# A change to a kernel

A Trainium2 kernel in Tile. Each change is traced through the code before it is run; then its result is given, and at the end why.

## The inputs

From the reference program:

~~~python
kernel_name = 'mk_flamingo_gated_d2_seqx_r4_c6ae40'
~~~

The reference program's inputs, by name, type and shape:

~~~text
x: float32 [16, 128, 512]
ctx_512: float32 [16, 128, 128]
g_xattn: float32 [2]
g_ffn: float32 [2]
L0_xattn_Wq: float32 [2048, 512]
L0_xattn_w_kc_q: float32 [16, 128, 384]
L0_xattn_w_kc_kv: float32 [16, 128, 128]
L0_xattn_W_qr: float32 [16, 384, 64]
L0_xattn_W_kr: float32 [16, 128, 64]
L0_xattn_Wo: float32 [512, 2048]
L0_ffn_Wr: float32 [512, 8]
L0_ffn_br: float32 [8]
L0_ffn_W1: float32 [512, 2048]
L0_ffn_b1: float32 [2048]
L0_ffn_W2: float32 [2048, 512]
L0_ffn_b2: float32 [512]
L0_ffn_A1: float32 [8, 16, 512]
L0_ffn_B1: float32 [8, 2048, 16]
L0_ffn_A2: float32 [8, 16, 2048]
L0_ffn_B2: float32 [8, 512, 16]
L1_xattn_Wq: float32 [512, 512]
L1_xattn_Wkv_expand: float32 [1024, 128]
L1_xattn_Wout: float32 [512, 512]
L1_ffn_U: float32 [8, 512, 64]
L1_ffn_V: float32 [8, 64, 512]
L1_ffn_W1: float32 [512, 512]
L1_ffn_b1: float32 [512]
L1_ffn_W2: float32 [512, 8]
L1_ffn_b2: float32 [8]
~~~

## The kernel

This version passes the check below. Parts that the changes do not touch are left out, as marked.

~~~python
from contextlib import ExitStack
import concourse.bass as bass
import concourse.tile as tile
from concourse import mybir
from concourse.bass import ts
from concourse.masks import make_causal_mask, make_identity
from concourse._compat import with_exitstack
F32 = mybir.dt.float32
AF = mybir.ActivationFunctionType
ALU = mybir.AluOpType
AX = mybir.AxisListType
PSUM = bass.MemoryType.PSUM
P = 128
NB = 16
D = 512
ND = D // P
GB = 4
NG = NB // GB
GT = GB * P
H = 16
NPAIR = H // 2
R = 64
QC = 3
FF = 2048
NF = FF // P
E = 8
ER = 16
LORA_SCALE = 2.0
HD = 32
K2 = 8
BK = 32
NK = P // BK
AHEAD = 2
R2 = 64
EPS = 1e-5
MASKED = -3.4028234663852886e38
# ... lines 37 to 46 left out
):
    nc = tc.nc
    const = ctx.enter_context(tc.tile_pool(name="const", bufs=1))
    xp = ctx.enter_context(tc.tile_pool(name="xp", bufs=1))
    wp = ctx.enter_context(tc.tile_pool(name="wp", bufs=1))
    lnp = ctx.enter_context(tc.tile_pool(name="lnp", bufs=2))
    ps_mm = ctx.enter_context(tc.tile_pool(name="ps_mm", bufs=4, space=PSUM))
    ps_tr = ctx.enter_context(tc.tile_pool(name="ps_tr", bufs=2, space=PSUM))
    ps_acc = ctx.enter_context(tc.tile_pool(name="ps_acc", bufs=2, space=PSUM))
    def mm_tile(name):
        return ps_mm.tile([P, 512], F32, tag="mm", name=name)
    def tr_tile(name):
        return ps_tr.tile([P, 512], F32, tag="tr", name=name)
    def acc_tile(name):
        return ps_acc.tile([P, 512], F32, tag="acc", name=name)
    flip = [0]
    def evacuate(dst, src):
        flip[0] ^= 1
        if flip[0]:
            nc.vector.tensor_copy(dst, src)
        else:
            nc.scalar.copy(dst, src)
    ident = const.tile([P, P], F32, name="ident")
    make_identity(nc, ident)
    mv1 = const.tile([P, NB, 2], F32, name="mv1")
    rstd1 = const.tile([P, NB], F32, name="rstd1")
    eps_t = const.tile([P, 1], F32, name="eps_t")
    nc.gpsimd.memset(eps_t, EPS)
    order = const.tile([P, E], F32, name="order")
    for e in range(E):
        nc.gpsimd.memset(order[:, e : e + 1], float(E - e))
    xt = []
    for b in range(NB):
        t = xp.tile([P, D], F32, tag=f"x{b}", name=f"x{b}")
        xt.append(t)
    gates = const.tile([P, 4], F32, name="gates")
    gate_x = [gates[:, i : i + 1] for i in range(2)]
    gate_f = [gates[:, 2 + i : 3 + i] for i in range(2)]
    cos_sb = const.tile([P, P], F32, name="cos_sb")
    sin_sb = const.tile([P, P], F32, name="sin_sb")
    wkr_sb = wp.tile([P, H * R], F32, tag="w4", name="wkr_sb")
    fq = wp.tile([P, ND, H * R], F32, tag="w16", name="fq")
    fo = wp.tile([P, H, D], F32, tag="w32a", name="fo")
    wr_sb = const.tile([P, ND, E], F32, name="wr_sb")
    br_sb = const.tile([P, E], F32, name="br_sb")
    bias1_sb = const.tile([P, NF], F32, name="bias1_sb")
    bias2_sb = const.tile([P, D], F32, name="bias2_sb")
    mw2_sb = const.tile([P, ND, K2], F32, name="mw2_sb")
    mb1_sb = const.tile([P, ND], F32, name="mb1_sb")
    mb2_sb = const.tile([P, K2], F32, name="mb2_sb")
    def layernorm_T(layer, g):
        n = f"{layer}_{g}"
        xnT = lnp.tile([P, ND, GT], F32, tag="xnT", name=f"xnT_{n}", bufs=1)
        mv = lnp.tile([P, GB, 2], F32, tag="mv", name=f"mv_{n}")
        for i in range(GB):
            st = lnp.tile([P, 6], F32, tag="st", name=f"st_{n}_{i}")
            nc.vector.bn_stats(st, xt[g * GB + i])
            nc.vector.bn_aggr(mv[:, i, :], st)
        rstd = lnp.tile([P, GB], F32, tag="rstd", name=f"rstd_{n}")
        nc.scalar.activation(rstd, mv[:, :, 1], AF.Sqrt, bias=eps_t)
        nc.vector.reciprocal(rstd, rstd)
        for i in range(GB):
            xn = lnp.tile([P, D], F32, tag="xn", name=f"xn_{n}_{i}")
            nc.vector.tensor_scalar(
                xn, xt[g * GB + i], mv[:, i, 0:1], rstd[:, i : i + 1],
                ALU.subtract, ALU.mult,
            )
            tr = tr_tile(f"xtr_{n}_{i}")
            for c in range(ND):
                nc.tensor.transpose(tr[:, ts(c, P)], xn[:, ts(c, P)], ident)
            evacuate(xnT[:, :, ts(i, P)], tr.rearrange("p (c t) -> p c t", t=P))
        return xnT
    ordered = [False]
    def matmul(*args, **kw):
        ins = nc.tensor.matmul(*args, **kw)
        if ordered[0]:
            tc.keep_in_program_order(ins)
    def transpose(*args):
        ins = nc.tensor.transpose(*args)
        if ordered[0]:
            tc.keep_in_program_order(ins)
    def send(dst, src):
        ins = nc.sync.dma_start(out=dst, in_=src)
        if ordered[0]:
            tc.keep_in_program_order(ins)
    def residual(b, ps, gate):
        nc.vector.scalar_tensor_tensor(xt[b], ps, gate, xt[b], ALU.mult, ALU.add)
    def exp_normalised(small, src, dst, n):
        nmx = small.tile([P, 4], F32, tag="nmx", name=f"nmx_{n}")
# ... lines 136 to 138 left out
        den = small.tile([P, 4], F32, tag="den", name=f"den_{n}")
        for i in range(4):
            nc.scalar.activation(
                dst[:, ts(i, P)], src[:, ts(i, P)], AF.Exp,
                bias=nmx[:, i : i + 1], accum_out=den[:, i : i + 1],
            )
        rden = small.tile([P, 4], F32, tag="rden", name=f"rden_{n}")
        nc.vector.reciprocal(rden, den)
        d3 = dst.rearrange("p (i l) -> p i l", l=P)
        nc.gpsimd.tensor_tensor(
            d3, d3, rden.unsqueeze(2).to_broadcast([P, 4, P]), ALU.mult
        )
    with tc.tile_pool(name="a0", bufs=2) as ap, tc.tile_pool(name="a0s", bufs=3) as sp:
        def load_kv(g):
            kv = ap.tile([P, GB, P], F32, tag="kv", name=f"kv_{g}", bufs=1)
            send(kv, kvc[g * GB : (g + 1) * GB].rearrange("b l d -> l b d"))
            return kv
        def rope(g, kv):
            kvr = ap.tile([P, GB, P], F32, tag="kvr", name=f"kvr_{g}")
            rot = ap.tile([P, GB, P], F32, tag="e", name=f"rot_{g}", bufs=3)
            half = P // 2
            cos_b = cos_sb.unsqueeze(1).to_broadcast([P, GB, P])
            nc.gpsimd.tensor_tensor(kvr, kv, cos_b, ALU.mult)
            for lo, hi in ((0, half), (half, 0)):
                nc.gpsimd.tensor_tensor(
                    rot[:, :, lo : lo + half], kv[:, :, hi : hi + half],
                    sin_sb[:, lo : lo + half].unsqueeze(1).to_broadcast([P, GB, half]),
                    ALU.mult,
                )
            nc.gpsimd.tensor_tensor(
                kvr[:, :, :half], kvr[:, :, :half], rot[:, :, :half], ALU.subtract
            )
            nc.gpsimd.tensor_tensor(
                kvr[:, :, half:], kvr[:, :, half:], rot[:, :, half:], ALU.add
            )
            return kvr
        def key(g, p, kvT):
            k_ps = tr_tile(f"k_ps{g}_{p}")
            matmul(k_ps, wkr_sb[:, ts(p, P)], kvT, start=True, stop=True)
            k_p = ap.tile([P, GT], F32, tag=f"k{p}", name=f"k_{g}_{p}", bufs=1)
            evacuate(k_p, k_ps)
            return k_p
        def query(g, p, xnT):
            q_ps = tr_tile(f"q_ps{g}_{p}")
            for c in range(ND):
                matmul(
                    q_ps, fq[:, c, ts(p, P)], xnT[:, c, :],
                    start=(c == 0), stop=(c == ND - 1),
                )
            q_p = ap.tile([P, GT], F32, tag=f"q{p}", name=f"q_{g}_{p}", bufs=1)
            evacuate(q_p, q_ps)
            return q_p
        kvr_0 = kvT_0 = xnT_0 = None
        k_0, q_0 = [], []
        right_pools = ExitStack()
        op = right_pools.enter_context(tc.tile_pool(name="foldo", bufs=4, side="right"))
        with tc.tile_pool(name="fold", bufs=3, side="right") as fp:
            loaded = []
            def load_pair(p):
                wq_p = fp.tile([P, 2, D], F32, tag="wq", name=f"wq_{p}")
                wcq_p = fp.tile([P, 2, QC, P], F32, tag="wcq", name=f"wcq_{p}")
                wqr_p = fp.tile([P, 2, QC, R], F32, tag="wqr", name=f"wqr_{p}")
                hs = slice(2 * p, 2 * p + 2)
                nc.sync.dma_start(
                    out=wcq_p, in_=wcqT[hs].rearrange("h (p c) k -> p h c k", c=QC)
                )
                nc.sync.dma_start(
                    out=wqr_p, in_=wqr[hs].rearrange("h (p c) r -> p h c r", c=QC)
                )
                nc.sync.dma_start(
                    out=wq_p,
                    in_=wq[2 * p * P : (2 * p + 2) * P, :].rearrange("(h p) d -> p h d", p=P),
                )
                loaded.append((wq_p, wcq_p, wqr_p))
            load_pair(0)
            kv_0 = load_kv(0)
            nc.scalar.dma_start(out=cos_sb, in_=cos_t)
            nc.scalar.dma_start(out=sin_sb, in_=sin_t)
            for b in range(GB):
                nc.scalar.dma_start(out=xt[b], in_=x[b])
            nc.scalar.dma_start(out=wkr_sb, in_=wkr)
            nc.scalar.dma_start(out=gates[:, 0:2], in_=g_x.partition_broadcast(P))
            nc.scalar.dma_start(out=gates[:, 2:4], in_=g_f.partition_broadcast(P))
            nc.scalar.activation(gates, gates, AF.Tanh)
            def fold_first(p):
                _, wcq_p, wqr_p = loaded[p]
                m_sb = fp.tile([P, 2, R], F32, tag="m", name=f"m_{p}")
                for j in range(2):
                    m_ps = mm_tile(f"m_ps{p}_{j}")
                    for c in range(QC):
                        nc.tensor.matmul(
                            m_ps[:, : 2 * R], wcq_p[:, j, c, :], wqr_p[:, :, c, :],
                            start=(c == 0), stop=(c == QC - 1),
                        )
                    nc.vector.tensor_copy(m_sb[:, j, :], m_ps[:, ts(j, R)])
                return m_sb
            def fold_second(p, m_sb):
                wq_p = loaded[p][0]
                for j in range(2):
                    f_ps = mm_tile(f"f_ps{p}_{j}")
                    for c in range(ND):
                        nc.tensor.matmul(
                            f_ps[:, ts(c, P)], wq_p[:, j, ts(c, P)], m_sb,
                            start=True, stop=True,
                        )
                    nc.scalar.copy(
                        fq[:, :, ts(2 * p + j, R)],
                        f_ps.rearrange("p (c r) -> p c r", r=P)[:, :, ts(j, R)],
                    )
            for p in range(1, 3):
                load_pair(p)
            m_next = fold_first(0)
            kvr_0 = rope(0, kv_0)
            tr = tr_tile("kvtr_0")
            for i in range(GB):
                nc.tensor.transpose(tr[:, ts(i, P)], kvr_0[:, i, :], ident)
            kvT_0 = ap.tile([P, GT], F32, tag="kvT", name="kvT_0", bufs=1)
            evacuate(kvT_0, tr)
            for p in range(NPAIR):
                m_now = m_next
                if p + 3 < NPAIR:
                    load_pair(p + 3)
                if p + 1 < NPAIR:
                    m_next = fold_first(p + 1)
                fold_second(p, m_now)
                k_0.append(key(0, p, kvT_0))
                if p == 0:
                    xnT_0 = layernorm_T("a0", 0)
                q_0.append(query(0, p, xnT_0))
        for b in range(GB, NB):
            nc.scalar.dma_start(out=xt[b], in_=x[b])
        rp = right_pools.enter_context(tc.tile_pool(name="a0r", bufs=2, side="right"))
        def load_outward(p):
            wckv_p = op.tile([P, 2, P], F32, tag="wckv", name=f"wckv_{p}")
            send(wckv_p, wckv[2 * p : 2 * p + 2].rearrange("h k d -> k h d"))
            wo_p = op.tile([P, 2, D], F32, tag="wo", name=f"wo_{p}")
            send(
                wo_p,
                woT[2 * p * P : (2 * p + 2) * P, :].rearrange("(h p) d -> p h d", p=P),
            )
            return wckv_p, wo_p
        def fold_outward(p, wckv_p, wo_p):
            for j in range(2):
                o_ps = tr_tile(f"o_ps{p}_{j}")
                matmul(o_ps, wckv_p[:, j, :], wo_p[:, j, :], start=True, stop=True)
                evacuate(fo[:, 2 * p + j, :], o_ps)
        outward = [load_outward(p) for p in range(4)]
        for t, src in (
            (wr_sb, f_wr.rearrange("(c p) e -> p c e", p=P)),
            (br_sb, f_br.partition_broadcast(P)),
            (bias1_sb, f_b1.rearrange("(c p) -> p c", p=P)),
            (bias2_sb, f_b2.partition_broadcast(P)),
            (mw2_sb, m_w2.rearrange("(c p) e -> p c e", p=P)),
            (mb1_sb, m_b1.rearrange("(c p) -> p c", p=P)),
            (mb2_sb, m_b2.partition_broadcast(P)),
        ):
            nc.sync.dma_start(out=t, in_=src)
        def deviations(g):
            mv = lnp.tile([P, GB, 2], F32, tag="mv", name=f"mv_a0_{g}")
            for i in range(GB):
                st = lnp.tile([P, 6], F32, tag="st", name=f"st_a0_{g}_{i}")
                tc.keep_in_program_order(nc.vector.bn_stats(st, xt[g * GB + i]))
                nc.vector.bn_aggr(mv[:, i, :], st)
            rstd = lnp.tile([P, GB], F32, tag="rstd", name=f"rstd_a0_{g}")
            nc.scalar.activation(rstd, mv[:, :, 1], AF.Sqrt, bias=eps_t)
            nc.vector.reciprocal(rstd, rstd)
            xnT = lnp.tile([P, ND, GT], F32, tag="xnT", name=f"xnT_a0_{g}", bufs=1)
            normal[g] = xnT, mv, rstd
        def normalise(g, i):
            xnT, mv, rstd = normal[g]
            xn = xns[g, i] = lnp.tile([P, D], F32, tag="xn", name=f"xn_a0_{g}_{i}")
            nc.vector.tensor_scalar(
                xn, xt[g * GB + i], mv[:, i, 0:1], rstd[:, i : i + 1],
                ALU.subtract, ALU.mult,
            )
        def turn(g, i):
            xnT = normal[g][0]
            xn = xns.pop((g, i))
            tr = acc_tile(f"xtr_a0_{g}_{i}")
            for c in range(ND):
                transpose(tr[:, ts(c, P)], xn[:, ts(c, P)], ident)
            evacuate(xnT[:, :, ts(i, P)], tr.rearrange("p (c t) -> p c t", t=P))
        xns = {}
        def latents(g):
            tr = acc_tile(f"kvtr_{g}")
            for i in range(GB):
                transpose(tr[:, ts(i, P)], roped[g][:, i, :], ident)
            kvT = ap.tile([P, GT], F32, tag="kvT", name=f"kvT_{g}", bufs=1)
            evacuate(kvT, tr)
            roped[g] = roped[g], kvT
        roped, normal = {0: (kvr_0, kvT_0)}, {}
        k_r, q_r = {0: k_0}, {0: q_0}
        ebs, eTs, cxs = {}, {}, {}
        def score(b):
            g, i = divmod(b, GB)
            scores = [mm_tile(f"s_ps{b}_{t}") for t in range(4)]
            for p in range(NPAIR):
                for j in range(2):
                    rows = slice(j * R, (j + 1) * R)
                    matmul(
                        scores[p // 4 * 2 + j][:, ts(p % 4, P)],
                        q_r[g][p][rows, ts(i, P)], k_r[g][p][rows, ts(i, P)],
                        start=True, stop=True,
                    )
            eb = rp.tile([P, H, P], F32, tag="eb", name=f"eb_{b}")
            eTs[b] = rp.tile([P, H, P], F32, tag="eT", name=f"eT_{b}")
            for t in range(4):
                e = ap.tile([P, 4 * P], F32, tag="e", name=f"e_{b}_{t}", bufs=3)
                exp_normalised(sp, scores[t], e, f"a0_{b}_{t}")
                nc.vector.transpose(
                    eb[:, 4 * t : 4 * t + 4, :], e.rearrange("p (n l) -> p n l", l=P)
                )
            ebs[b] = eb
        def carry(b):
            for q in range(NK):
                for k in range(NK):
                    send(eTs[b][ts(k, BK), :, ts(q, BK)], ebs[b][ts(q, BK), :, ts(k, BK)])
        def gather(b):
            g, i = divmod(b, GB)
            cxs[b] = []
            for t in range(4):
                c_ps = tr_tile(f"c_ps{b}_{t}")
                matmul(
                    c_ps, roped[g][0][:, i, :],
                    eTs[b][:, 4 * t : 4 * t + 4, :].rearrange("p n q -> p (n q)"),
                    start=True, stop=True,
                )
                c_sb = ap.tile([P, 4 * P], F32, tag=f"c{t}", name=f"c_{b}_{t}", bufs=1)
                evacuate(c_sb, c_ps)
                cxs[b].append(c_sb)
        def project(b):
            y_ps = acc_tile(f"y_ps{b}")
            for t in range(4):
                for n in range(4):
                    h = 8 * (t // 2) + 2 * n + t % 2
                    matmul(
                        y_ps, cxs[b][t][:, ts(n, P)], fo[:, h, :],
                        start=(t == 0 and n == 0), stop=(t == 3 and n == 3),
                    )
            residual(b, y_ps, gate_x[0])
        def keys_and_queries(g, pairs):
            for p in pairs:
                k_r[g].append(key(g, p, roped[g][1]))
                q_r[g].append(query(g, p, normal[g][0]))
        def load_quarters(u):
            q = op.tile([P, 4, 2, P], F32, tag="wo", name=f"quarters_{u}")
            if u < NF // 2:
                near, far = ts(u, P), ts(u + NF // 2, P)
                for n, (half, cols) in enumerate(((0, near), (1, near), (1, far), (0, far))):
                    rows = slice(half * 2 * P, (half + 1) * 2 * P)
                    send(q[:, n], f_w1[rows, cols].rearrange("(c p) f -> p c f", p=P))
            else:
                for n in range(2):
                    rows = slice((u - NF // 2 + n * NF // 2) * P, (u - NF // 2 + n * NF // 2 + 1) * P)
                    send(
                        q[:, 2 * n : 2 * n + 2],
                        f_w2[rows].rearrange("p (h c f) -> p h c f", h=2, c=2),
                    )
            sums = op.tile([P, 4, 2, P], F32, tag="wo", name=f"sums_{u}")
            return q, sums
        def sum_quarters(u, q, sums):
            a, b, c, d = [q[:, n] for n in range(4)]
            if u < NF // 2:
                parts = ((d, c, ALU.add), (sums[:, 0], a, ALU.subtract),
                         (a, d, ALU.subtract), (b, sums[:, 1], ALU.subtract))
            else:
                parts = ((b, a, ALU.subtract), (d, sums[:, 0], ALU.subtract),
                         (d, b, ALU.subtract), (c, sums[:, 1], ALU.subtract))
            for n, (x0, x1, what) in enumerate(parts):
                nc.gpsimd.tensor_tensor(sums[:, n], x0, x1, what)
        def keep_quarters(u, q, sums):
            if u < NF // 2:
                send(w1_kept[u][:, :3], q[:, :3])
                send(w1_kept[u][:, 3:], sums)
            else:
                c = u - NF // 2
                flat = sums.rearrange("p n c f -> p n (c f)")
                for n in range(4):
                    send(w2_kept[n][:, c, :], flat[:, n])
        wd = ctx.enter_context(tc.tile_pool(name="wd", bufs=1, space=bass.MemoryType.DRAM))
        w1_kept = [wd.tile([P, 7, 2, P], F32, name=f"w1_{u}") for u in range(NF // 2)]
        w2_kept = [wd.tile([P, NF // 2, D // 2], F32, name=f"w2_{n}") for n in range(4)]
        quarters = []
        def combine_next():
            t = len(quarters)
            quarters.append(load_quarters(t) if t < NF else None)
            if 1 <= t <= NF:
                sum_quarters(t - 1, *quarters[t - 1])
            if 2 <= t <= NF + 1:
                keep_quarters(t - 2, *quarters[t - 2])
        def load_up(g, m):
            w = ups[g, m] = ring1[:, m % 2, : 7 * 2 * P].rearrange(
                "p (n c f) -> p n c f", n=7, c=2
            )
            send(w, w1_kept[m])
        ups = {}
        ordered[0] = True
        score(0)
        for p in range(NPAIR):
            fold_outward(p, *outward[p])
            if p + 4 < NPAIR:
                outward.append(load_outward(p + 4))
            if p == 3:
                kv_next = load_kv(1)
                score(1)
                carry(0)
                roped[1] = rope(1, kv_next)
                deviations(1)
                for i in range(2):
                    normalise(1, i)
        latents(1)
        for i in range(GB):
            turn(1, i)
            if i + 2 < GB:
                normalise(1, i + 2)
        for s in range(NB + AHEAD):
            b = s - AHEAD
            g = s // GB + 1
            if b >= 0:
                gather(b)
            if g < NG and g > 1 and s % GB == 2:
                latents(g)
            if g < NG and g > 1 and s % GB >= 2:
                for i in range(2):
                    turn(g, s % GB * 2 - 4 + i)
            if AHEAD <= s < NB:
                score(s)
            if s == NB + AHEAD - 1:
                right_pools.close()
                wf_pool = tc.tile_pool(name="wf", bufs=1, side="right")
                wf = wf_pool.__enter__()
                a1_sb = wf.tile([P, ND, E * ER], F32, name="a1_sb")
                b1_sb = wf.tile([P, FF], F32, name="b1_sb")
                a2_sb = wf.tile([P, NF, E * ER], F32, name="a2_sb")
                b2_sb = wf.tile([P, D], F32, name="b2_sb")
                send(a1_sb, f_a1T.rearrange("(c p) r -> p c r", p=P))
                ring1 = wp.tile([P, 2, FF], F32, tag="w16", name="ring1")
                for m in range(2):
                    load_up(0, m)
                send(b1_sb, f_b1T)
                send(a2_sb, f_a2T.rearrange("(c p) r -> p c r", p=P))
                send(b2_sb, f_b2T)
            if b >= 0:
                project(b)
            if 0 < s < NB:
                carry(s)
            for _ in range(0 if s < AHEAD else 2 if s % GB < 2 else 1):
                combine_next()
            if g < NG and (g > 1 or s % GB == 3):
                if s % GB in (1, 2):
                    if s % GB == 1:
                        roped[g] = rope(g, kv_next)
                        deviations(g)
                    for i in range(2):
                        normalise(g, s % GB * 2 - 2 + i)
                elif s % GB == 0:
                    kv_next = load_kv(g)
                elif s % GB == 3:
                    k_r[g], q_r[g] = [], []
                    keys_and_queries(g, range(NPAIR))
    half = GT // 2
    lo, hi = slice(0, half), slice(half, GT)
    pool0 = ExitStack()
    fp = pool0.enter_context(tc.tile_pool(name="f0", bufs=1))
    tp = pool0.enter_context(tc.tile_pool(name="f0t", bufs=8))
    sp = pool0.enter_context(tc.tile_pool(name="f0s", bufs=1))
    ring2 = wp.tile([P, 4, NF // 2, D // 2], F32, tag="w32a", name="ring2")
    s3 = ring2[:, 3]
    b2_d = fp.tile([P, D // 2], F32, name="b2_d")
    nc.vector.tensor_tensor(b2_d, b2_sb[:, : D // 2], b2_sb[:, D // 2 :], ALU.subtract)
    downs = []
    def load_down():
        n = len(downs)
        if n == 7 * NG:
            return
        w = ring2[:, n % 3]
        downs.append(w)
        near, far = f_w2[: FF // 2], f_w2[FF // 2 :]
        src = (
# ... lines 518 to 523 left out
    for _ in range(3):
# ... lines 525 to 527 left out
    def measure(g):
        q = Group()
        q.g = g
        q.mv = lnp.tile([P, GB, 2], F32, tag="mv", name=f"mv_f0_{g}")
        for i in range(GB):
            st = lnp.tile([P, 6], F32, tag="st", name=f"st_f0_{g}_{i}")
            nc.vector.bn_stats(st, xt[g * GB + i])
            nc.vector.bn_aggr(q.mv[:, i, :], st)
        q.rstd = lnp.tile([P, GB], F32, tag="rstd", name=f"rstd_f0_{g}")
        nc.scalar.activation(q.rstd, q.mv[:, :, 1], AF.Sqrt, bias=eps_t)
        nc.vector.reciprocal(q.rstd, q.rstd)
        return q
    def standardise(q, part):
        g = q.g
        if part == 0:
            q.xnT = lnp.tile([P, ND, GT], F32, tag="xnT", name=f"xnT_f0_{g}", bufs=1)
        for i in range(2 * part, 2 * part + 2):
            xn = lnp.tile([P, D], F32, tag="xn", name=f"xn_f0_{g}_{i}")
            nc.vector.tensor_scalar(
                xn, xt[g * GB + i], q.mv[:, i, 0:1], q.rstd[:, i : i + 1],
                ALU.subtract, ALU.mult,
            )
            tr = tr_tile(f"xtr_f0_{g}_{i}")
            for c in range(ND):
                transpose(tr[:, ts(c, P)], xn[:, ts(c, P)], ident)
            evacuate(q.xnT[:, :, ts(i, P)], tr.rearrange("p (c t) -> p c t", t=P))
    def moments1(b):
        st = lnp.tile([P, 6], F32, tag="st", name=f"st_a1_{b}")
        nc.vector.bn_stats(st, xt[b])
        nc.vector.bn_aggr(mv1[:, b, :], st)
    def deviations1(bs):
        nc.scalar.activation(rstd1[:, bs], mv1[:, bs, 1], AF.Sqrt, bias=eps_t)
        nc.vector.reciprocal(rstd1[:, bs], rstd1[:, bs])
    def tokens1(b, dst):
        xn = lnp.tile([P, D], F32, tag="xn", name=f"xn_a1_{b}")
        nc.vector.tensor_scalar(
            xn, xt[b], mv1[:, b, 0:1], rstd1[:, b : b + 1], ALU.subtract, ALU.mult
        )
        tr = tr_tile(f"xtr_a1_{b}")
        for c in range(ND):
            transpose(tr[:, ts(c, P)], xn[:, ts(c, P)], ident)
        evacuate(dst[:, :, ts(b % GB, P)], tr.rearrange("p (c t) -> p c t", t=P))
    def route(q):
        g, xnT = q.g, q.xnT
        r_ps = mm_tile(f"r_ps{g}")
        for i in range(GB):
            for c in range(ND):
                matmul(
                    r_ps[:, ts(i, E)], xnT[:, c, ts(i, P)], wr_sb[:, c, :],
                    start=(c == 0), stop=(c == ND - 1),
                )
        def small(name, w=E):
            shape = [P, GB, w] if w > 1 else [P, GB]
            return sp.tile(shape, F32, tag=name, name=f"{name}_{g}")
        def per_token(v):
            return v.unsqueeze(2).to_broadcast([P, GB, E])
# ... lines 584 to 589 left out
        nc.vector.tensor_reduce(top, pr, AX.X, ALU.max)
        nc.vector.tensor_tensor(pr, pr, per_token(top), ALU.subtract)
        nc.scalar.activation(pr, pr, AF.Exp)
        tot = small("tot", 1)
        nc.vector.tensor_reduce(tot, pr, AX.X, ALU.add)
        nc.vector.reciprocal(tot, tot)
        nc.vector.tensor_tensor(pr, pr, per_token(tot), ALU.mult)
        w_k, sel_k = [], []
        for k in range(2):
# ... lines 599 to 602 left out
            nc.vector.tensor_tensor(
                sel, sel, order.unsqueeze(1).to_broadcast([P, GB, E]), ALU.mult
            )
            first = small(f"first{k}", 1)
            nc.vector.tensor_reduce(first, sel, AX.X, ALU.max)
            nc.vector.tensor_tensor(sel, sel, per_token(first), ALU.is_equal)
            if k == 0:
                nc.vector.scalar_tensor_tensor(pr, sel, -4.0, pr, ALU.mult, ALU.add)
            w_k.append(w)
            sel_k.append(sel)
        q.ratio, q.first, q.both = small("ratio", 1), small("gw0", 1), small("gws", 1)
        nc.vector.reciprocal(q.ratio, w_k[0])
        nc.vector.tensor_tensor(q.ratio, q.ratio, w_k[1], ALU.mult)
        nc.vector.tensor_tensor(q.both, w_k[0], w_k[1], ALU.add)
        nc.vector.tensor_scalar(q.both, q.both, gate_f[0], None, ALU.mult)
        nc.vector.tensor_scalar(q.first, w_k[0], gate_f[0], None, ALU.mult)
        q.sel = sel_k
    def spread(q):
        g = q.g
        q.selT = []
        for what in range(3):
            wide = tp.tile([P, GB * E, ER], F32, tag="t", name=f"wide_{g}_{what}")
            if what < 2:
# ... lines 626 to 628 left out
                )
            else:
                nc.gpsimd.tensor_copy(
                    wide.rearrange("p (i e) r -> p i (e r)", e=E),
# ... lines 633 to 636 left out
            for i in range(GB):
                transpose(tr[:, ts(i, P)], wide[:, i, :], ident)
            t = fp.tile([P, GT], F32, tag=f"selT{what}", name=f"selT_{g}_{what}")
            evacuate(t, tr)
            q.selT.append(t)
        q.ratioT = q.selT[2]
        t_ps = tr_tile(f"t_ps{g}")
        for c in range(ND):
            matmul(
                t_ps, a1_sb[:, c, :], q.xnT[:, c, :], start=(c == 0), stop=(c == ND - 1)
            )
        q.t1 = []
        for k in range(2):
            t = fp.tile([P, GT], F32, tag=f"t1_{k}", name=f"t1_{g}_{k}")
            nc.vector.scalar_tensor_tensor(
                t, t_ps, LORA_SCALE, q.selT[k], ALU.mult, ALU.mult
            )
            q.t1.append(t)
    def quarter_tokens(q):
        g, xnT = q.g, q.xnT
        b11, b12 = xnT[:, :2, lo], xnT[:, :2, hi]
        b21, b22 = xnT[:, 2:, lo], xnT[:, 2:, hi]
        t_1, t_2, t_3, t_4 = [
            fp.tile([P, 2, half], F32, tag=f"T{n}", name=f"T{n}_{g}") for n in range(4)
        ]
        nc.vector.tensor_tensor(t_1, b12, b11, ALU.subtract)
        nc.vector.tensor_tensor(t_2, b22, t_1, ALU.subtract)
        nc.gpsimd.tensor_tensor(t_3, b22, b12, ALU.subtract)
        nc.vector.tensor_tensor(t_4, b21, t_2, ALU.subtract)
        q.rhs = [b11, b21, t_4, t_1, t_2, t_3, b22]
    def up_pair(q, m):
        g = q.g
        w = ups.pop((g, m))
        far = m + NF // 2
        bias, bias_f = bias1_sb[:, m : m + 1], bias1_sb[:, far : far + 1]
        ps = [tr_tile(f"hs_ps{g}_{m}_{n}") for n in range(2)]
        ps += [mm_tile(f"ht_ps{g}_{m}_{n}") for n in range(2)]
        def product(bank, cols, n):
            dst = ps[bank][:, cols]
            for c in range(2):
                matmul(dst, w[:, n, c, :], q.rhs[n][:, c, :], start=c == 0, stop=c == 1)
            return dst
        def part(name):
            return fp.tile([P, half], F32, tag=name, name=f"{name}_{g}_{m}", bufs=2)
        def biased_sum(dst, product, bias, other):
            nc.vector.scalar_tensor_tensor(dst, product, bias, other, ALU.add, ALU.add)
        base = tp.tile([P, GT], F32, tag="t", name=f"base_{g}_{m}")
        base_f = tp.tile([P, GT], F32, tag="t", name=f"base_{g}_{far}")
        p1, u2, u3, u4 = part("p1"), part("u2"), part("u3"), part("u4")
        nc.scalar.copy(p1, product(0, lo, 0))
        biased_sum(base[:, lo], product(1, lo, 1), bias, p1)
        nc.vector.tensor_tensor(u2, product(2, lo, 4), p1, ALU.add)
        nc.vector.tensor_tensor(u3, product(0, hi, 5), u2, ALU.add)
        p5 = product(1, hi, 3)
        nc.vector.tensor_tensor(u4, p5, u2, ALU.add)
        biased_sum(base_f[:, hi], p5, bias_f, u3)
        biased_sum(base[:, hi], product(2, hi, 6), bias, u4)
        biased_sum(base_f[:, lo], product(3, lo, 2), bias_f, u3)
        if m + 2 < NF // 2:
            load_up(g, m + 2)
        elif g + 1 < NG:
            load_up(g + 1, m + 2 - NF // 2)
        return base, base_f
    def adapt_pair(q, m, bases):
        g = q.g
        if m == 0:
            q.near = fp.tile([P, NF // 2, 2, half], F32, tag="near", name=f"near_{g}")
            q.far = fp.tile([P, NF // 2, 2, half], F32, tag="far", name=f"far_{g}")
            q.s2 = fp.tile([P, NF // 2, half], F32, tag="s2", name=f"s2_{g}")
        acts = []
        for j, base in enumerate(bases):
            f = m + j * NF // 2
            second = tp.tile([P, GT], F32, tag="t", name=f"a_{g}_{f}")
            for k, a in ((1, second), (0, base)):
# ... lines 711 to 713 left out
                nc.scalar.activation(a, a, AF.Gelu_apprx_tanh)
            nc.vector.tensor_tensor(second, second, q.ratioT, ALU.mult)
            mix = (q.near, q.far)[j][:, m].rearrange("p h t -> p (h t)")
            nc.gpsimd.tensor_tensor(mix, base, second, ALU.add)
            acts.append((f, (base, second)))
        a11, a21, a22 = q.near[:, m, 0], q.near[:, m, 1], q.far[:, m, 1]
        nc.gpsimd.tensor_tensor(s3[:, m], a11, a21, ALU.subtract)
        nc.gpsimd.tensor_tensor(a21, a21, a22, ALU.add)
        nc.gpsimd.tensor_tensor(q.s2[:, m], a21, a11, ALU.subtract)
        return acts
    def adapt(q, m, acts):
        if m == 0:
            q.t2_ps = [acc_tile(f"t2_ps{q.g}_{k}") for k in range(2)]
        for f, act in acts:
            for k in range(2):
                matmul(
                    q.t2_ps[k], a2_sb[:, f, :], act[k],
                    start=(f == 0), stop=(f == NF - 1),
                )
    def second_ranks(q):
        g = q.g
        t2 = []
        for k in range(2):
            t = tp.tile([P, GT], F32, tag="t", name=f"t2_{g}_{k}")
            nc.vector.scalar_tensor_tensor(
                t, q.t2_ps[k], LORA_SCALE, q.selT[k], ALU.mult, ALU.mult
            )
            t2.append(t)
        nc.vector.tensor_tensor(t2[0], t2[0], t2[1], ALU.add)
        q.t2 = t2[0]
    def down(q, n):
# ... lines 745 to 751 left out
        for i in range(2):
            dst = y_ps[:, ts(i, half)]
            for c in range(NF // 2):
                matmul(
                    dst, a[:, c, ts(i, P)], w[:, c, :],
                    start=(c == 0), stop=(c == NF // 2 - 1 and extra is None),
                )
            if extra is not None:
                t = 2 * extra[0] + i
                matmul(dst, q.t2[:, ts(t, P)], extra[1], start=False, stop=True)
        if n == 2:
            a12 = q.far[:, :, 0]
            nc.gpsimd.tensor_tensor(a12, a12, q.s2, ALU.subtract)
        targets = (
            ((0, lo), (0, hi), (1, lo), (1, hi)), ((0, hi), (1, lo), (1, hi)), ((0, lo),),
            ((1, lo), (1, hi)), ((0, hi), (1, hi)), ((0, hi),), ((1, lo),),
        )[n]
        for i in range(2):
            for h, cols in targets:
                t = 2 * h + i
                dst = xt[g * GB + t][:, cols]
                nc.vector.scalar_tensor_tensor(
                    dst, y_ps[:, ts(i, half)], q.first[:, t : t + 1], dst,
                    ALU.mult, ALU.add,
                )
        load_down()
    def bias_out(q):
        for i in range(GB):
            b = q.g * GB + i
            nc.vector.scalar_tensor_tensor(
                xt[b], bias2_sb, q.both[:, i : i + 1], xt[b], ALU.mult, ALU.add
            )
    q = measure(0)
# ... lines 785 to 788 left out
    for g in range(NG):
        held = None
        for m in range(NF // 2):
            bases = up_pair(q, m)
            if g == 0 and m == 0:
                spread(q)
            if held is not None:
                adapt(q, m - 1, held)
            held = adapt_pair(q, m, bases)
            if g > 0 and m == 3:
                for b in range((g - 1) * GB, g * GB):
                    moments1(b)
        last = g == NG - 1
        if last:
            deviations1(slice(0, g * GB))
        else:
            nxt = measure(g + 1)
        down(q, 0)
# ... lines 807 to 809 left out
        for n in range(1, 7):
            down(q, n)
            if last:
                if n == 1:
                    xa_0 = lnp.tile([P, ND, GT], F32, tag="xnT", name="xnT_a1_0", bufs=1)
# ... lines 815 to 829 left out
    aqo_sb = wp.tile([P, 2 * ND, D], F32, tag="w16", name="aqo_sb")
    nc.sync.dma_start(out=aqo_sb[:, :ND, :], in_=a_wqT.rearrange("(c p) d -> p c d", p=P))
    nc.sync.dma_start(out=aqo_sb[:, ND:, :], in_=a_woT.rearrange("(c p) d -> p c d", p=P))
    akv_sb = wp.tile([P, 2 * D], F32, tag="w4", name="akv_sb")
    nc.sync.dma_start(out=akv_sb, in_=a_wkvT)
    wf_pool.__exit__(None, None, None)
    wm = ctx.enter_context(tc.tile_pool(name="wm", bufs=1, side="right"))
    mw_sb = wm.tile([P, 3 * ND, D], F32, name="mw_sb")
    for i, w in enumerate((m_w1, m_vT, m_uT)):
        nc.sync.dma_start(
            out=mw_sb[:, i * ND : (i + 1) * ND, :], in_=w.rearrange("(c p) d -> p c d", p=P)
        )
    scratch = wp.tile([P, 2 + AHEAD, H, P], F32, tag="w32a", name="scratch")
    nc.gpsimd.memset(scratch[:, :AHEAD], 0.0)
    with tc.tile_pool(name="l1", bufs=2) as ap, tc.tile_pool(name="l1s", bufs=3) as sp:
        scale = 1.0 / float(HD) ** 0.5
        causal = sp.tile([P, P], F32, name="causal", bufs=1)
# ... lines 847 to 849 left out
        def drain(dst, src):
            if near[0]:
                nc.vector.tensor_copy(dst, src)
            else:
                evacuate(dst, src)
        mvf = sp.tile([P, NB, 2], F32, tag="mvf", name="mvf", bufs=1)
        rstdf = sp.tile([P, NB], F32, tag="rstdf", name="rstdf", bufs=1)
        def normal(b):
            xn = lnp.tile([P, D], F32, tag="xn", name=f"xn_f1_{b}")
            nc.vector.tensor_scalar(
                xn, xt[b], mvf[:, b, 0:1], rstdf[:, b : b + 1], ALU.subtract, ALU.mult
            )
            return xn
        def turned(layer, b, xn, dst):
            tr = tr_tile(f"xtr_{layer}_{b}")
            for c in range(ND):
                transpose(tr[:, ts(c, P)], xn[:, ts(c, P)], ident)
            drain(dst[:, :, ts(b % GB, P)], tr.rearrange("p (c t) -> p c t", t=P))
        kv, kvT, xa, ks, qs = {}, {}, {}, {}, {}
        def load_latents(g):
            kv[g] = ap.tile([P, GB, P], F32, tag="kv", name=f"kv1_{g}", bufs=1)
            send(kv[g], kvc[g * GB : (g + 1) * GB].rearrange("b l d -> l b d"))
        def latents(g):
            tr = tr_tile(f"kv1tr_{g}")
            for i in range(GB):
                transpose(tr[:, ts(i, P)], kv[g][:, i, :], ident)
            kvT[g] = ap.tile([P, GT], F32, tag="kvT", name=f"kv1T_{g}")
            drain(kvT[g], tr)
            if g + 1 < NG:
                load_latents(g + 1)
        def keys(g, c):
            k_ps = tr_tile(f"k1_ps{g}_{c}")
            matmul(k_ps, akv_sb[:, ts(c, P)], kvT[g], start=True, stop=True)
            k_c = ap.tile([P, GT], F32, tag=f"k{c}", name=f"k1_{g}_{c}", bufs=1)
            drain(k_c, k_ps)
            ks.setdefault(g, []).append(k_c)
        def tokens(g, i):
            if i == 0:
                xa[g] = lnp.tile([P, ND, GT], F32, tag="xnT", name=f"xnT_a1_{g}", bufs=1)
            tokens1(g * GB + i, xa[g])
        def queries(g, c):
            q_ps = tr_tile(f"q1_ps{g}_{c}")
            for d in range(ND):
                matmul(
                    q_ps, aqo_sb[:, d, ts(c, P)], xa[g][:, d, :],
                    start=(d == 0), stop=(d == ND - 1),
                )
            q_c = ap.tile([P, GT], F32, tag=f"q{c}", name=f"q1_{g}_{c}")
            drain(q_c, q_ps)
            qs.setdefault(g, []).append(q_c)
        vs, eTs, ebs, oTs = {}, {}, {}, {}
        def score(b):
            g, i = divmod(b, GB)
            v_ps = tr_tile(f"v1_ps{b}")
            matmul(
                v_ps, kvT[g][:, ts(i, P)], akv_sb[:, D:], start=True, stop=True
            )
            vs[b] = ap.tile([P, D], F32, tag="v", name=f"v1_{b}", bufs=AHEAD + 1)
            nc.scalar.copy(vs[b], v_ps)
            scores = [mm_tile(f"s1_ps{b}_{j}") for j in range(4)]
            for jp in range(2):
                for c in range(ND):
                    for j in (2 * jp, 2 * jp + 1):
                        rows = slice(j * HD, (j + 1) * HD)
                        matmul(
                            scores[j][:, ts(c, P)],
                            qs[g][c][rows, ts(i, P)], ks[g][c][rows, ts(i, P)],
                            start=True, stop=True,
                        )
            eTs[b] = scratch[:, b % AHEAD]
            ebs[b] = scratch[:, AHEAD + b % 2]
            for j in range(4):
                e = ap.tile([P, 4 * P], F32, tag="e", name=f"e1_{b}_{j}", bufs=4)
                nc.vector.scalar_tensor_tensor(
                    e.rearrange("p (c l) -> p c l", l=P),
                    scores[j].rearrange("p (c l) -> p c l", l=P),
                    scale, causal_b, ALU.mult, ALU.add,
                )
                exp_normalised(sp, e, e, f"a1_{b}_{j}")
                nc.vector.transpose(
                    ebs[b][:, 4 * j : 4 * j + 4, :], e.rearrange("p (c l) -> p c l", l=P)
                )
        def carry(b):
            for q in range(NK):
                for k in range(q + 1):
                    send(eTs[b][ts(k, BK), :, ts(q, BK)], ebs[b][ts(q, BK), :, ts(k, BK)])
        def values(b):
            o_ps = acc_tile(f"o1_ps{b}")
            for c in range(ND):
                for j in range(4):
                    h = 4 * c + j
                    matmul(
                        o_ps[j * HD : (j + 1) * HD, ts(c, P)],
                        vs[b][:, ts(h, HD)], eTs[b][:, 4 * j + c, :],
                        start=True, stop=True,
                    )
            oTs[b] = ap.tile([P, 4 * P], F32, tag="oT", name=f"o1T_{b}")
            nc.scalar.copy(oTs[b], o_ps)
        def project(b):
            y_ps = acc_tile(f"y1_ps{b}")
            for c in range(ND):
                matmul(
                    y_ps, oTs[b][:, ts(c, P)], aqo_sb[:, ND + c, :],
                    start=(c == 0), stop=(c == ND - 1),
                )
            residual(b, y_ps, gate_x[1])
            st = lnp.tile([P, 6], F32, tag="st", name=f"st_f1_{b}")
            nc.vector.bn_stats(st, xt[b])
            nc.vector.bn_aggr(mvf[:, b, :], st)
        xf, hs, al, av, avT = {}, {}, {}, {}, {}
        def ffn_tokens(g):
            xf[g] = ap.tile([P, ND, GT], F32, tag="xf", name=f"xnT_f1_{g}")
            bs = slice(g * GB, (g + 1) * GB)
            nc.scalar.activation(rstdf[:, bs], mvf[:, bs, 1], AF.Sqrt, bias=eps_t)
            nc.vector.reciprocal(rstdf[:, bs], rstdf[:, bs])
            for b in range(g * GB, (g + 1) * GB):
                turned("f1", b, normal(b), xf[g])
        def hidden(g, c):
# ... lines 968 to 973 left out
            h_c = ap.tile([P, GT], F32, tag=f"h{c}", name=f"h1_{g}_{c}", bufs=1)
# ... lines 975 to 981 left out
        def shares(g):
# ... lines 983 to 989 left out
            a = al[g] = sp.tile([P, GB, K2], F32, tag="al", name=f"al_{g}")
# ... lines 991 to 994 left out
            red = sp.tile([P, GB], F32, tag="red", name=f"red_{g}")
# ... lines 996 to 1002 left out
        def ranks(b):
# ... lines 1004 to 1010 left out
            av[b] = ap.tile([P, D], F32, tag="av", name=f"av_{b}")
# ... lines 1012 to 1016 left out
        def turn_ranks(b):
            tr = tr_tile(f"avtr_{b}")
            for c in range(ND):
                transpose(tr[:, ts(c, P)], av[b][:, ts(c, P)], ident)
            avT[b] = ap.tile([P, D], F32, tag="avT", name=f"avT_{b}")
            drain(avT[b], tr)
        def mixture(b):
            y_ps = acc_tile(f"my_ps{b}")
            for c in range(ND):
                matmul(
                    y_ps, avT[b][:, ts(c, P)], mw_sb[:, 2 * ND + c, :],
                    start=(c == 0), stop=(c == ND - 1),
                )
            residual(b, y_ps, gate_f[1])
            done.append(b)
        done = []
        def store(keep):
            while len(done) > keep:
                b = done.pop(0)
                send(out[b], xt[b])
        def next_queries(g):
            for i in range(GB):
                yield 3, lambda i=i: tokens(g, i)
            for c in range(ND):
                yield 16, lambda c=c: queries(g, c)
        def mixtures(g):
            for c in range(ND):
                yield 16, lambda c=c: hidden(g, c)
            yield 5, lambda: shares(g)
            b = g * GB
            for n in range(GB + 2):
                if n < GB:
                    yield 16, lambda n=n: ranks(b + n)
                if 1 <= n <= GB:
                    yield 3, lambda n=n: turn_ranks(b + n - 1)
                if 2 <= n:
                    yield 16, lambda n=n: mixture(b + n - 2)
        def at(step, units):
            return [(step, n, u) for n, u in units]
# ... lines 1056 to 1059 left out
        def take(step, cost):
            owed[0] += cost
            while owed[0] > 0:
                if not fill or fill[0][0] > step:
                    owed[0] = 0
                    break
                _, n, unit = fill.pop(0)
                unit()
                owed[0] -= n
# ... lines 1069 to 1110 left out
        for _, unit in mixtures(NG - 1):
# ... lines 1112 to 1114 left out
def _rope_tables():
    import numpy as np
    inv = np.float32(1.0) / np.power(
        np.float32(10000.0), np.arange(0, P, 2, dtype=np.float32) / np.float32(P)
    )
    freqs = np.arange(P, dtype=np.float32)[:, None] * inv.astype(np.float32)[None, :]
    sin = np.repeat(np.sin(freqs), 2, axis=-1).astype(np.float32)
    cos = np.repeat(np.cos(freqs), 2, axis=-1).astype(np.float32)
    return sin, cos
def kernel(**inputs):
# ... lines 1125 to 1164 left out
    for name, v in arrays.items():
        v = np.ascontiguousarray(v)
        sent[f"in_{name}"] = v
        aps.append(
            nc.dram_tensor(
# ... lines 1170 to 1172 left out
    aps.append(nc.dram_tensor("out_0", (NB, P, D), F32, kind="ExternalOutput").ap())
# ... lines 1174 to 1178 left out
~~~

## The check

Each version is built for the chip and then run in the instruction-level simulator with its race detector on. The run must end, and the outputs must be finite and agree with the reference within bounds. A version can fail by a data race, a semaphore race, a deadlock, NaN or inf, wrong values, a read of memory that it has not written, or a refusal by the build. The simulator fills memory that was never written with NaN and refuses most reads of bytes that still belong to an earlier tile. Tile gives a tile its slot at its first write; tiles of one tag take their slots in the order in which the code first writes them, while other ready work may be reordered; a deadlock over slots is found when the kernel is built. The race detector takes semaphore waits and drains, with what follows from them, as order. Queue order serves between TensorE's matmuls and transposes, except in the row-tile case below; on another engine it does not order a compute instruction's write after an earlier compute instruction's read, whatever the distance. It also counts as data races, when nothing orders them, two engines on one PSUM bank and 32-partition quadrant, reads included; two matmuls from different row tiles of one tiling mode into one bank and quadrant; and two Pool instructions in which different Q7 cores both read or both write the same 16 partitions, the cores being counted from each operand's start partition. A wait on an engine's compute instruction covers its earlier compute instructions. Most reads of SBUF or PSUM bytes last written under another tensor's name are refused, padding included.

## Change 1, to the kernel above

~~~diff
--- before.py
+++ after.py
@@ -188,6 +188,33 @@
             q_p = ap.tile([P, GT], F32, tag=f"q{p}", name=f"q_{g}_{p}", bufs=1)
             evacuate(q_p, q_ps)
             return q_p
+        normal, xns, turned = {}, {}, {}
+        def deviations(g):
+            mv = lnp.tile([P, GB, 2], F32, tag="mv", name=f"mv_a0_{g}")
+            for i in range(GB):
+                st = lnp.tile([P, 6], F32, tag="st", name=f"st_a0_{g}_{i}")
+                tc.keep_in_program_order(nc.vector.bn_stats(st, xt[g * GB + i]))
+                nc.vector.bn_aggr(mv[:, i, :], st)
+            rstd = lnp.tile([P, GB], F32, tag="rstd", name=f"rstd_a0_{g}")
+            nc.scalar.activation(rstd, mv[:, :, 1], AF.Sqrt, bias=eps_t)
+            nc.vector.reciprocal(rstd, rstd)
+            normal[g] = mv, rstd
+        def normalise(g, i):
+            mv, rstd = normal[g]
+            xn = xns[g, i] = lnp.tile([P, D], F32, tag="xn", name=f"xn_a0_{g}_{i}")
+            nc.vector.tensor_scalar(
+                xn, xt[g * GB + i], mv[:, i, 0:1], rstd[:, i : i + 1],
+                ALU.subtract, ALU.mult,
+            )
+        def turn(g, i):
+            xn = xns.pop((g, i))
+            if i == 0:
+                turned[g] = lnp.tile([P, ND, GT], F32, tag="xnT", name=f"xnT_a0_{g}", bufs=1)
+            xnT = turned[g]
+            tr = acc_tile(f"xtr_a0_{g}_{i}")
+            for c in range(ND):
+                transpose(tr[:, ts(c, P)], xn[:, ts(c, P)], ident)
+            evacuate(xnT[:, :, ts(i, P)], tr.rearrange("p (c t) -> p c t", t=P))
         kvr_0 = kvT_0 = xnT_0 = None
         k_0, q_0 = [], []
         right_pools = ExitStack()
@@ -258,6 +285,9 @@
                 m_now = m_next
                 if p + 3 < NPAIR:
                     load_pair(p + 3)
+                if p + 4 == NPAIR:
+                    for b in range(GB, NB):
+                        nc.sync.dma_start(out=xt[b], in_=x[b])
                 if p + 1 < NPAIR:
                     m_next = fold_first(p + 1)
                 fold_second(p, m_now)
@@ -265,8 +295,10 @@
                 if p == 0:
                     xnT_0 = layernorm_T("a0", 0)
                 q_0.append(query(0, p, xnT_0))
-        for b in range(GB, NB):
-            nc.scalar.dma_start(out=xt[b], in_=x[b])
+                if p == NPAIR - 2:
+                    deviations(1)
+                    for i in range(2):
+                        normalise(1, i)
         rp = right_pools.enter_context(tc.tile_pool(name="a0r", bufs=2, side="right"))
         def load_outward(p):
             wckv_p = op.tile([P, 2, P], F32, tag="wckv", name=f"wckv_{p}")
@@ -293,32 +325,6 @@
             (mb2_sb, m_b2.partition_broadcast(P)),
         ):
             nc.sync.dma_start(out=t, in_=src)
-        def deviations(g):
-            mv = lnp.tile([P, GB, 2], F32, tag="mv", name=f"mv_a0_{g}")
-            for i in range(GB):
-                st = lnp.tile([P, 6], F32, tag="st", name=f"st_a0_{g}_{i}")
-                tc.keep_in_program_order(nc.vector.bn_stats(st, xt[g * GB + i]))
-                nc.vector.bn_aggr(mv[:, i, :], st)
-            rstd = lnp.tile([P, GB], F32, tag="rstd", name=f"rstd_a0_{g}")
-            nc.scalar.activation(rstd, mv[:, :, 1], AF.Sqrt, bias=eps_t)
-            nc.vector.reciprocal(rstd, rstd)
-            xnT = lnp.tile([P, ND, GT], F32, tag="xnT", name=f"xnT_a0_{g}", bufs=1)
-            normal[g] = xnT, mv, rstd
-        def normalise(g, i):
-            xnT, mv, rstd = normal[g]
-            xn = xns[g, i] = lnp.tile([P, D], F32, tag="xn", name=f"xn_a0_{g}_{i}")
-            nc.vector.tensor_scalar(
-                xn, xt[g * GB + i], mv[:, i, 0:1], rstd[:, i : i + 1],
-                ALU.subtract, ALU.mult,
-            )
-        def turn(g, i):
-            xnT = normal[g][0]
-            xn = xns.pop((g, i))
-            tr = acc_tile(f"xtr_a0_{g}_{i}")
-            for c in range(ND):
-                transpose(tr[:, ts(c, P)], xn[:, ts(c, P)], ident)
-            evacuate(xnT[:, :, ts(i, P)], tr.rearrange("p (c t) -> p c t", t=P))
-        xns = {}
         def latents(g):
             tr = acc_tile(f"kvtr_{g}")
             for i in range(GB):
@@ -326,7 +332,7 @@
             kvT = ap.tile([P, GT], F32, tag="kvT", name=f"kvT_{g}", bufs=1)
             evacuate(kvT, tr)
             roped[g] = roped[g], kvT
-        roped, normal = {0: (kvr_0, kvT_0)}, {}
+        roped = {0: (kvr_0, kvT_0)}
         k_r, q_r = {0: k_0}, {0: q_0}
         ebs, eTs, cxs = {}, {}, {}
         def score(b):
@@ -379,7 +385,7 @@
         def keys_and_queries(g, pairs):
             for p in pairs:
                 k_r[g].append(key(g, p, roped[g][1]))
-                q_r[g].append(query(g, p, normal[g][0]))
+                q_r[g].append(query(g, p, turned[g]))
         def load_quarters(u):
             q = op.tile([P, 4, 2, P], F32, tag="wo", name=f"quarters_{u}")
             if u < NF // 2:
@@ -443,14 +449,10 @@
                 score(1)
                 carry(0)
                 roped[1] = rope(1, kv_next)
-                deviations(1)
-                for i in range(2):
-                    normalise(1, i)
         latents(1)
-        for i in range(GB):
+        for i in range(2):
             turn(1, i)
-            if i + 2 < GB:
-                normalise(1, i + 2)
+            normalise(1, i + 2)
         for s in range(NB + AHEAD):
             b = s - AHEAD
             g = s // GB + 1
@@ -458,9 +460,9 @@
                 gather(b)
             if g < NG and g > 1 and s % GB == 2:
                 latents(g)
-            if g < NG and g > 1 and s % GB >= 2:
+            if g < NG and s % GB >= 2 and (g > 1 or s == 2):
                 for i in range(2):
-                    turn(g, s % GB * 2 - 4 + i)
+                    turn(g, i + 2 if g == 1 else s % GB * 2 - 4 + i)
             if AHEAD <= s < NB:
                 score(s)
             if s == NB + AHEAD - 1:
~~~

### Trace

**Step 1. Hunks in order.**
- Hunk 1 moves `deviations`, `normalise` and `turn` ahead of the fold. The dicts `normal`, `xns` and `turned` now exist there. `normal[g]` holds `mv, rstd`. The `xnT` tile is created in `turn` at `i == 0`. Tags: mv, st, rstd, xn, xnT, acc.
- Hunk 2: at p = 4 the loads of x[4..15] go on `nc.sync`.
- Hunk 3: the scalar-queue loads after the fold go away. At p = 6, `deviations(1)`, `normalise(1, 0)` and `normalise(1, 1)` run.
- Hunk 4 removes the old definitions and `xns = {}`.
- Hunk 5: `roped` alone is assigned.
- Hunk 6: the query operand becomes `turned[g]`.
- Hunk 7: the calls at outward p = 3 go. Before the main loop there are `turn(1, 0)`, `normalise(1, 2)`, `turn(1, 1)`, `normalise(1, 3)`.
- Hunk 8: at s = 2, turns 2 and 3 of group 1 run. Later groups keep their index formula.

**Step 2. Names and closures.** Is anything reset or unpacked wrongly? `normal[g] = mv, rstd` is unpacked by `mv, rstd = normal[g]`, two and two. `turn` takes its destination from `turned[g]`, and no printed user of `normal[g][0]` remains. The old `roped, normal = ..., {}` would have erased `normal[1]` set at p = 6, but hunk 5 drops that part. The old `xns = {}` is gone too, so the entries (1,0) and (1,1) survive.

The helper `transpose` is defined above `exp_normalised`, and `acc_tile` near the top, so both exist at the new place.

The name `turned` is later rebound by `def turned(layer, b, xn, dst)` in the same function. `turn` and `keys_and_queries` run only inside the `a0` block, before that def executes. `ffn_tokens` calls `turned("f1", ...)` after it. Each use sees the object it needs. `normal` is rebound in the same way by `def normal(b)`, after the last call to `normalise`.

**Step 3. Loads of x.** Who writes xt[4..7] before `bn_stats` reads them? At p = 4, `p + 4 == NPAIR` holds once (NPAIR = 8), and b runs 4..15: twelve loads, each into its own tag `x{b}`. `deviations(1)` is traced at p = 6, after them, so Tile records a read after write with a semaphore wait. `layernorm_T("a0", 0)` reads xt[0..3], which the scalar queue still loads earlier. Groups 2 and 3 read xt[8..15] at s = 5 and s = 9. `residual(b)` writes xt[b] first at s = 2, for b = 0.

Is `nc.sync` legal here? It is a plain fp32 copy from DRAM to SBUF on a queue the kernel already uses. The Trainium skill's DMA page says that two DMAs on one queue are not ordered in completion and that the completion semaphore orders their users. Nothing here relies on queue order, because the destinations are disjoint.

**Step 4. The sync queue and the fold slots.** Can the x loads block the fold? At p = 4, `load_pair(7)` comes first; with bufs=3 it needs pair 4's slot, released by `fold_second(4)` of the same trip. The x loads wait for no slot. `fold_first(5)` and `fold_second(4)` need pairs 5 and 4, loaded earlier. Even with the x loads queued behind `load_pair(7)`, nothing that releases pair 4 reads xt[4..15]. At p = 6, bn_stats waits for x loads, which wait at most for p = 4 work. No cycle forms.

**Step 5. `keep_in_program_order` before `ordered[0] = True`.** The four `bn_stats` at p = 6 become the first kept instructions. Could one be held behind something later in the code? The kept instructions are traced in code order, and what the four need (xt[4..7], st slots) comes earlier. The later kept matmuls and sends follow them. Any edge thus points from earlier to later.

**Step 6. The xn slots (bufs=2).** First writes by hand: xn_0_0..xn_0_3 in `layernorm_T` at p = 0, each released by its transposes there. At p = 6, xn_1_0 and xn_1_1 take both slots. No xn is written in the rest of the fold or in the outward loop. Then `turn(1, 0)` reads xn_1_0, `normalise(1, 2)` takes that slot, `turn(1, 1)` reads xn_1_1, and `normalise(1, 3)` takes the other. These two stay until s = 2. Is another xn written at s = 0 or 1? The lower block needs `g > 1 or s % GB == 3`; with g = 1 it is skipped. The next xn is (2,0) at s = 5. At most two live, and each release precedes the next claim.

**Step 7. mv, rstd, st.** mv_0 and rstd_0 end in `layernorm_T`. mv_1 and rstd_1 live from p = 6 to `normalise(1, 3)`, and group 2 claims its pair at s = 5. `st` tiles die at their `bn_aggr`. `eps_t` was set at the start.

**Step 8. xnT (bufs=1).** xnT_a0_0 is read last by `query(0, 7)`. xnT_a0_1 is first written by the evacuation in `turn(1, 0)`, after the fold, so the single slot is free by then. Columns 0..255 of each chunk come before the loop.

At s = 2: g = 1, `s == 2`, i = 0,1 give `turn(1, 2)` and `turn(1, 3)`, filling 256..511. At s = 3 the turn condition is false (g = 1, s not 2), so `xns.pop` is not repeated. Then `keys_and_queries(1, ...)` reads the full tile. Is any group 1 query needed earlier? `score(2)` and `score(3)` use group 0; `score(4)` is at s = 4. No unwritten column is read.

Group 2: s = 6 gives i = 0,1 with allocation at i = 0, and s = 7 gives i = 2,3. Its normalise calls at s = 5 give tiles 0,1 and at s = 6 tiles 2,3, after that trip's turns. Group 3 repeats this at s = 9..11. At s = 14, g = 4 fails `g < NG`.

**Step 9. The acc banks (bufs=2).** Before the loop: kvtr_1, xtr_1_0, xtr_1_1. At s = 2: xtr_1_2, xtr_1_3, then y_ps0. Could y_ps0 wait for ever? It needs xtr_1_2's evacuation, which writes xnT_1, already owned. The transposes come before `score(2)` in the kept order and need only finished xn tiles. `gather(0)` uses tr banks and awaits `carry(0)`, sent in the outward loop. Nothing cyclic appears.

**Step 10. Engine choice in `evacuate`.** Moving turns changes the order of the `evacuate` calls, which alternate between VectorE and ScalarE. Each evacuates a whole bank-sized tile, with Tile's waits after the writes. Both engines may read PSUM and write SBUF in fp32, so a flipped choice stays legal. No GpSimd instruction gains a PSUM operand.

**Step 11. Removed waits and pool reuse.** Dropping the scalar loads removes only waits on them; consumers now wait on the sync loads. The foldo and a0r tiles hold none of the moved data, since the moved tiles are in `lnp` and `xp`. Pool sizes do not change.

**Step 12. Weighing.** No fault is found. The riskiest access is the query at s = 3 reading all four quarters of `turned[1]` after the split. `turn(g, i + 2 if g == 1 else ...)` under `s == 2` closes it. The long hold of xn_1_2 and xn_1_3 is closed by the absence of any xn writer before s = 5. The kept `bn_stats` inside the fold leaves a small doubt about the scheduler. The forecast is a pass.

Verdict before the run: it passes the check (chance of passing: 90 in 100).

### Result

The version passed the check. It also gave the right result on a Trainium2 chip.

## Why change 1 passed

A near version read memory that it had not written, or went out of bounds:

~~~text
RuntimeError: Attempt to read data for sbuf tensor x4_98 (id: 15) accessed memory that's uninitialized
~~~

From that version to this one:

~~~diff
--- before.py
+++ after.py
@@ -286,4 +286,7 @@
                 if p + 3 < NPAIR:
                     load_pair(p + 3)
+                if p + 4 == NPAIR:
+                    for b in range(GB, NB):
+                        nc.sync.dma_start(out=xt[b], in_=x[b])
                 if p + 1 < NPAIR:
                     m_next = fold_first(p + 1)
@@ -297,6 +300,4 @@
                     for i in range(2):
                         normalise(1, i)
-        for b in range(GB, NB):
-            nc.scalar.dma_start(out=xt[b], in_=x[b])
         rp = right_pools.enter_context(tc.tile_pool(name="a0r", bufs=2, side="right"))
         def load_outward(p):
@@ -450,8 +451,7 @@
                 roped[1] = rope(1, kv_next)
         latents(1)
-        for i in range(GB):
+        for i in range(2):
             turn(1, i)
-            if i + 2 < GB:
-                normalise(1, i + 2)
+            normalise(1, i + 2)
         for s in range(NB + AHEAD):
             b = s - AHEAD
@@ -461,7 +461,7 @@
             if g < NG and g > 1 and s % GB == 2:
                 latents(g)
-            if g < NG and g > 1 and s % GB >= 2:
+            if g < NG and s % GB >= 2 and (g > 1 or s == 2):
                 for i in range(2):
-                    turn(g, s % GB * 2 - 4 + i)
+                    turn(g, i + 2 if g == 1 else s % GB * 2 - 4 + i)
             if AHEAD <= s < NB:
                 score(s)
~~~

The tight spot is the first read of xt[4..7]. `deviations(1)` now runs at p = 6, inside the fold loop, and `bn_stats` reads `xt[g * GB + i]` there. The loads of x[4..7] must therefore come earlier in the code. `if p + 4 == NPAIR:` holds at p = 4, two trips before, so each `nc.sync.dma_start(out=xt[b], in_=x[b])` is traced as a write before the read, and Tile makes the reader wait for it.

The near version kept `for b in range(GB, NB):` with `nc.scalar.dma_start(out=xt[b], in_=x[b])` after the loop. Its `bn_stats` of group 1 then had no earlier write to depend on, and the message names `x4_98` as uninitialized: xt[4], the first tile of that group. The message names no instruction; the `bn_stats` on xt[4] is the likely reader.

The rule comes from the code's order and the message: Tile takes dependencies from accesses already traced, so a load written later cannot supply an earlier read. In the kernel before the change, `deviations(1)` stood in the outward loop, after those loads.

The split turns also hold: `s == 2` fills the last two column blocks of `turned[1]` before `keys_and_queries` reads them at s = 3. Whether the new turn order alone would fail was not run.

The trace in hindsight. The forecast was right. Step 3 decided it: twelve loads at p = 4, traced before the `bn_stats` of p = 6. The near version's message confirms that this order is what matters. Step 12 ranked the query at s = 3 as the riskiest access; the message points to the read of xt[4], which step 3 had already closed. Recounted and right: the turns of group 1 before the loop and at s = 2, group 2's first xn at s = 5, pair 7 taking pair 4's slot. The pass settles step 12's scheduler doubt for this build. None rested on left-out lines.

To carry over. When a read is moved up in a Tile kernel, find the DMA that fills its tile and check that it is still written earlier in the code, since a load traced after the read gives that read nothing to wait for and leaves the bytes unwritten at the read.
